# A change to a kernel

A Trainium2 kernel in raw Bass. Each change is traced through the code before it is run; then its result is given, and at the end why.

## The inputs

From the reference program:

~~~python
kernel_name = 'mk_gnn_resnorm_d1_gnn_r8_2c6a2f'
~~~

The reference program's inputs, by name, type and shape:

~~~text
x: float32 [6250, 128]
src: int32 [106250]
dst: int32 [106250]
edge_attr_128: float32 [106250, 128]
L0_gnn_W1_ni: float32 [128, 128]
L0_gnn_W1_nj: float32 [128, 128]
L0_gnn_W1_fij: float32 [128, 128]
L0_gnn_W1_node: float32 [128, 128]
L0_gnn_attn1: float32 [128]
L0_gnn_W2_ni: float32 [128, 128]
L0_gnn_W2_nj: float32 [128, 128]
L0_gnn_W2_fij: float32 [128, 128]
L0_gnn_W2_node: float32 [128, 128]
L0_gnn_attn2: float32 [128]
~~~

## The kernel

This version passes the check below. Parts that the changes do not touch are left out, as marked.

~~~python
import concourse.bass as bass
from concourse import mybir
from contextlib import ExitStack
N, E, D = 6250, 106250, 128
P = 128
TG = 4
GC = 8
GS = 4
AHEAD = 5
WIN = 64
TC = TG * GC
W = TG * P
CH = -(-E // (TC * P))
NT = CH * TC
NG = CH * GC
NS = -(-(N + P) // W)
NP = NS * W
XB = 3
BIG = 1e38
SLOPE = 0.2
EPS = 1e-5
SORTED = "dst lies in [0, N], its padding at N"
class Layer:
    def __init__(self, sem, n, edges_in, proj_dst, table, g2_out):
        self.n = n
        self.edges_in, self.proj_dst, self.table, self.g2_out = edges_in, proj_dst, table, g2_out
        self.loaded = [sem(f"loaded{n}_{g}") for g in range(GS)]
        self.gathered = [[sem(f"gathered{n}_{b}_{g}") for g in range(GC)] for b in range(XB)]
        self.idx_ready = sem(f"idx_ready{n}")
        self.xt_made = sem(f"xt_made{n}")
        self.xt_copied = sem(f"xt_copied{n}")
        self.onehot_made = sem(f"onehot_made{n}")
        self.z_made = sem(f"z_made{n}")
        self.z_copied = sem(f"z_copied{n}")
        self.z_used = sem(f"z_used{n}")
        self.f_made = sem(f"f_made{n}")
        self.score_made = sem(f"score_made{n}")
        self.score_copied = sem(f"score_copied{n}")
        self.g2_made = sem(f"g2_made{n}")
        self.g2_copied = sem(f"g2_copied{n}")
        self.g2_stored = [sem(f"g2_stored{n}_{g}") for g in range(GS)]
        self.soft_pe = sem(f"soft_pe{n}")
        self.soft_dve = sem(f"soft_dve{n}")
        self.soft_act = sem(f"soft_act{n}")
        self.a_made = sem(f"a_made{n}")
        self.num_made = sem(f"num_made{n}")
        self.num_added = sem(f"num_added{n}")
        self.dve_step = sem(f"dve_step{n}")
class Steps:
    def __init__(self, eng, sem):
        self.eng, self.sem, self.base, self.k = eng, sem, 0, 0
    def __call__(self, ins):
        self.k += 1
        ins.then_inc(self.sem, 1)
        self.eng.wait_ge(self.sem, self.base + self.k)
def above(eng, sem, value):
    if not isinstance(value, int) or value > 0:
        eng.wait_ge(sem, value)
def program(nc, eT, xT, xrows, idxT, dstT, dstR, dst8, ends, w_fij1, w_ni1, w_nj1, w_node1, attn1,
            w_fij2, w_ni2, w_nj2, w_node2, attn2, out):
    f32, bf16, i32 = mybir.dt.float32, mybir.dt.bfloat16, mybir.dt.int32
    ALU, ACT = mybir.AluOpType, mybir.ActivationFunctionType
    PE_, DVE_, SP_ = mybir.EngineType.PE, mybir.EngineType.DVE, mybir.EngineType.SP
    proj1 = nc.dram_tensor("proj1", [NP, D], f32, kind="Internal").ap()
    proj2 = nc.dram_tensor("proj2", [NP, D], f32, kind="Internal").ap()
    h0rows = nc.dram_tensor("h0rows", [NP, D], f32, kind="Internal").ap()
    g2T = nc.dram_tensor("g2T", [NG, P, W], f32, kind="Internal").ap()
    relrow = nc.dram_tensor("relrow", [NG, W], bf16, kind="Internal").ap()
    relrow_g = nc.dram_tensor("relrow_g", [NG, W], bf16, kind="Internal").ap()
    ctx = ExitStack()
    with ctx:
        def sb(name, shape, dt=f32):
            return ctx.enter_context(nc.sbuf_tensor(name, shape, dt))
        def pb(name):
            return ctx.enter_context(nc.psum_tensor(name, [P, W], f32))
        def sem(name):
            return ctx.enter_context(nc.semaphore(name))
# ... lines 78 to 80 left out
        ones = sb("ones", [P, P])
        wts = sb("wts", [P, 8, P])
        attn = sb("attn", [P, 2])
        attn_at = sb("attn_at", [P, 2, 2 * TC - 1])
        FIJ, NI, NJ, NODE = 0, 1, 2, 3
# ... lines 86 to 105 left out
        rel8g = sb("rel8g", [NT // 8, 2, W], bf16)
        edge_in = [sb(f"edge_in{g}", [P, W]) for g in range(GS)]
        window = [sb(f"window{g}", [P, TG, P]) for g in range(GS)]
        rel_bc = [sb(f"rel_bc{g}", [P, W], bf16) for g in range(GS)]
        xsrc = [sb(f"xsrc{b}", [P, TC, P]) for b in range(XB)]
        idx_slot = [sb(f"idx_slot{b}", [P, TC], i32) for b in range(XB)]
        xsT = [sb(f"xsT{s}", [P, W]) for s in range(2)]
        onehot = [sb(f"onehot{s}", [P, W]) for s in range(2)]
        zc = [sb(f"zc{s}", [P, W]) for s in range(2)]
        zs = [sb(f"zs{s}", [P, W]) for s in range(2)]
        fT = [sb(f"fT{s}", [P, W]) for s in range(2)]
        g2s = [sb(f"g2s{s}", [P, W]) for s in range(2)]
        amat = [sb(f"amat{s}", [P, TG, P]) for s in range(2)]
        apair = [a[:, :, :].rearrange("p i (h j) -> p (i h) j", j=WIN) for a in amat]
        numT = sb("numT", [P, NP])
        score_sb = sb("score_sb", [TC, P])
        keep = sb("keep", [TC, P + 1])
        pen = sb("pen", [TC, P + 1])
# ... lines 124 to 138 left out
        u3 = sb("u3", [1, TC])
        ecar = sb("ecar", [1, 2])
        cfac = sb("cfac", [1, 1])
        rcol = sb("rcol", [P, TC])
        wcol = sb("wcol", [P, TC + 1])
        relc = sb("relc", [P, TC])
        slab = zc
        natA = [sb(f"natA{s}", [P, TG, P]) for s in range(2)]
        natB = [t[:, :].rearrange("p (b d) -> p b d", b=TG) for t in g2s]
        stats = sb("stats", [P, TG, 6])
        mv = sb("mv", [P, TG, 2])
        std = sb("std", [P, TG])
        rstd = sb("rstd", [P, TG])
        shift = sb("shift", [P, TG])
        bXT, bG2, bSC, bSM = pb("bXT"), pb("bG2"), pb("bSC"), pb("bSM")
        bZ = [pb("bZ0"), pb("bZ1")]
        bAG = [pb("bAG0"), pb("bAG1")]
        END_F, END_B = bSM[0:1, 128:128 + TC], bSM[0:1, 160:160 + TC]
        CD = bSM[0:TC, 192:194]
        SEND_F, SEND_B = bSM[0:1, 224:224 + TC], bSM[0:1, 256:256 + TC]
        SCD = bSM[0:TC, 288:290]
        ACOL, TCOL, CCOL = bSM[:, 320:320 + TC], bSM[:, 352:352 + TC], bSM[:, 384:385]
# ... lines 161 to 167 left out
        rel8_made = sem("rel8_made")
        rel_stored = sem("rel_stored")
        fits_made = sem("fits_made")
        attn_made = sem("attn_made")
        rel_made = sem("rel_made")
        dve_pro = sem("dve_pro")
        L1 = Layer(sem, 1, eT, proj1, xrows, g2T)
        L2 = Layer(sem, 2, g2T, proj2, h0rows, None)
        p_in = [sem("p_in0"), sem("p_in1")]
        p_made = sem("p_made")
        p_copied = sem("p_copied")
        p_stored = [sem("p_stored0"), sem("p_stored1")]
        m_in = [sem("m_in0"), sem("m_in1")]
        m_ht = sem("m_ht")
# ... lines 182 to 189 left out
        e_in = [sem("e_in0"), sem("e_in1")]
# ... lines 191 to 202 left out
        def slabs(eng, body):
            body(0, 0, 0)
            body(1, 1, 0)
            turns = NS // 2 - 1
            with eng.Fori(0, turns) as j:
                body(j * 2 + 2, 0, j + 1)
                body(j * 2 + 3, 1, j + 1)
            for m in range(2 + 2 * turns, NS):
                body(m, m % 2, m // 2)
        @block.sync
        def _(sp):
# ... lines 214 to 219 left out
            def slab_in(arrived, used):
                def body(m, s, r):
                    above(sp, used, m - 1)
                    sp.dma_start(slab[s][:, :], xT[:, bass.ds(m * W, W)]).then_inc(arrived[s], 16)
                return body
            slab_p = slab_in(p_in, p_made)
# ... lines 226 to 232 left out
            def load_layer(L, narrow):
                def first_nodes(row, at, count):
                    _, first = nc.values_load_multi_w_load_instructions(
                        row[0:1, bass.ds(at, count)], engines=(SP_,), min_val=0, max_val=N,
                        skip_runtime_bounds_check_because=SORTED)
                    return first
                def chunk(c):
                    if narrow:
                        first = first_nodes(group_row, c * GC, GC)
                    for g in range(GC):
                        n, q = c * GC + g, g % GS
                        above(sp, L.z_made, n - (GS - 1))
                        above(sp, L.z_used, n - (GS - 1))
                        sp.dma_start(edge_in[q][:, :], L.edges_in[bass.ds(n, 1), :, :].rearrange(
                            "o p w -> (o p) w")).then_inc(L.loaded[q], 16)
                        if narrow:
                            sp.dma_start(rel_bc[q][0:WIN, :], relrow_g[bass.ds(n, 1), :].partition_broadcast(WIN)
                                         ).then_inc(L.loaded[q], 16)
                            sp.dma_start(window[q][0:WIN, 0, :], L.proj_dst[bass.ds(first[g], WIN), :]
                                         ).then_inc(L.loaded[q], 16)
                        else:
                            first = first_nodes(base_row, n * TG, TG)
                            sp.dma_start(rel_bc[q][:, :], relrow[bass.ds(n, 1), :].partition_broadcast(P)
                                         ).then_inc(L.loaded[q], 16)
                            for i in range(TG):
                                sp.dma_start(window[q][:, i, :],
                                             L.proj_dst[bass.ds(first[i], P), :]
                                             ).then_inc(L.loaded[q], 16)
                        if L.g2_out is not None and not (isinstance(c, int) and n < GS):
                            store_g2(L, n - GS, g % 2)
                return chunk
            def store_g2(L, n, s):
                sp.wait_ge(L.g2_copied, n + 1)
                sp.dma_start(L.g2_out[bass.ds(n, 1), :, :].rearrange("o p w -> (o p) w"), g2s[s][:, :]
                             ).then_inc(L.g2_stored[s], 16)
            def layer(L, narrow):
                chunk = load_layer(L, narrow)
                chunk(0)
                with sp.Fori(1, CH) as c:
                    chunk(c)
                if L.g2_out is not None:
                    for n in range(NG - GS, NG):
                        store_g2(L, n, n % 2)
                    for s in range(2):
                        sp.wait_ge(L.g2_stored[s], 16 * (NG // 2))
            sp.wait_ge(fits_made, 1)
            fit = nc.sync.value_load(fits[0:1, 0:1], min_val=0, max_val=1)
            def either(L):
                with sp.If(fit == 1):
                    layer(L, True)
                with sp.Else():
                    layer(L, False)
            for s in range(2):
                sp.wait_ge(p_stored[s], 16 * ((NS + 1 - s) // 2))
            sp.wait_ge(graph_in, 16 * 5)
            either(L1)
            slab_m = slab_in(m_in, m_h0)
            def middle(m, s, r):
                slab_m(m, s, r)
                if not isinstance(m, int) or m >= 1:
                    rows_out(m - 1, 1 - s)
            def rows_out(m, s):
                sp.wait_ge(m_rows_copied, m + 1)
                sp.dma_start(rows4(h0rows, m), natB[s][:, :, :]).then_inc(m_rows_stored[s], 16)
            slabs(sp, middle)
            rows_out(NS - 1, (NS - 1) % 2)
            for s in range(2):
                sp.wait_ge(m_rows_stored[s], 16 * ((NS + 1 - s) // 2))
                sp.wait_ge(m_proj_stored[s], 16 * ((NS + 1 - s) // 2))
            either(L2)
            slab_e = slab_in(e_in, e_y)
            def end(m, s, r):
                slab_e(m, s, r)
                if not isinstance(m, int) or m >= 1:
                    y_out(m - 1, 1 - s)
            def y_out(m, s):
                sp.wait_ge(e_out, m + 1)
                sp.dma_start(rows4(out, m), natA[s][:, :, :]).then_inc(e_stored[s], 16)
# ... lines 311 to 328 left out
            def layer(L):
                def chunk(c, b, again):
                    if again:
                        pool.wait_ge(L.num_made, (c - XB) * GC + 1)
                    nc.gpsimd.tensor_copy(idx_slot[b][:, :], idx_all[:, bass.ds(c * TC, TC)]
                                          ).then_inc(L.idx_ready, 1)
                    pool.wait_ge(L.idx_ready, c + 1)
                    pool.sem_inc(pool_passed, 1)
                    for g in range(GC):
                        if again:
                            pool.wait_ge(L.num_made, (c - XB) * GC + g + 1)
                            pool.sem_inc(pool_passed, 1)
                        for i in range(g * TG, g * TG + TG):
                            pool.indirect_dma_start(
                                xsrc[b][:, i, :], None, L.table,
                                bass.IndirectOffsetOnAxis(ap=idx_slot[b][:, i:i + 1], axis=0)
                            ).then_inc(L.gathered[b][g], 16)
                for c in range(XB):
                    chunk(c, c, False)
                turns = (CH - XB) // XB
                with pool.Fori(0, turns) as j:
                    for b in range(XB):
                        chunk(j * XB + (XB + b), b, True)
                for c in range(XB + turns * XB, CH):
                    chunk(c, c % XB, True)
# ... lines 354 to 358 left out
        def _(act):
            for k, w in enumerate(consts):
                act.dma_start(wts[:, k, :], w).then_inc(const_in, 16)
            act.dma_start(attn[:, 0:1], attn1).then_inc(const_in, 16)
            act.dma_start(attn[:, 1:2], attn2).then_inc(const_in, 16)
            def project(m, s, r):
                act.wait_ge(p_made, m + 1)
                above(act, p_stored[s], r * 16)
                nc.scalar.copy(natA[s][:, :, :].rearrange("p b d -> p (b d)"), bAG[s][:, :]).then_inc(p_copied, 1)
                act.wait_ge(p_copied, m + 1)
                act.dma_start(rows4(proj1, m), natA[s][:, :, :]).then_inc(p_stored[s], 16)
            slabs(act, project)
            def layer(L):
                def slot(c, g, front, soft):
                    n, s = c * GC + g, g % 2
                    if soft and g == 3:
                        act.wait_ge(L.soft_dve, (c - 1) * 6 + 3)
                        nc.scalar.activation(aexp[:, :], seg[:, :], ACT.Exp)
                        nc.scalar.activation(ecar[0:1, 1:2], ecar[0:1, 0:1], ACT.Exp).then_inc(L.soft_act, 1)
                    if front and L.g2_out is not None:
                        act.wait_ge(L.z_made, n + 1)
                        above(act, L.z_used, n - 1)
                        nc.scalar.copy(zc[s][:, :], bZ[s][:, :]).then_inc(L.z_copied, 1)
                    if g == 0 and soft:
                        act.wait_ge(L.score_made, c * GC)
                        above(act, L.soft_dve, (c - 1) * 6 - 3)
                        nc.scalar.copy(score_sb[:, :], bSC[0:TC, 0:P]).then_inc(L.score_copied, 1)
                    if L.g2_out is not None and not (isinstance(c, int) and (n == 0 or n > NG)):
                        q = (g - 1) % 2
                        act.wait_ge(L.g2_made, n)
                        above(act, L.g2_stored[q], (c * (GC // 2) + (g - 1) // 2) * 16)
                        nc.scalar.copy(g2s[q][:, :], bG2[:, :]).then_inc(L.g2_copied, 1)
                    if front and not (isinstance(c, int) and n == NG - 1):
                        copy_rows(n + 1, 1 - s)
                def copy_rows(n, s):
                    act.wait_ge(L.xt_made, n + 1)
                    above(act, L.z_made, n - 1)
                    nc.scalar.copy(xsT[s][:, :], bXT[:, :]).then_inc(L.xt_copied, 1)
                def turn(c, front, soft):
                    for g in range(GC):
                        slot(c, g, front, soft)
                copy_rows(0, 0)
                turn(0, True, False)
                turn(1, True, True)
                with act.Fori(2, CH - 1) as c:
                    turn(c, True, True)
                turn(CH - 1, True, True)
                turn(CH, False, True)
            layer(L1)
            def middle(m, s, r):
                act.wait_ge(m_proj, m + 1)
                above(act, m_proj_stored[s], r * 16)
                nc.scalar.copy(natA[s][:, :, :].rearrange("p b d -> p (b d)"), bAG[s][:, :]
                               ).then_inc(m_proj_copied, 1)
                act.wait_ge(m_proj_copied, m + 1)
                act.dma_start(rows4(proj2, m), natA[s][:, :, :]).then_inc(m_proj_stored[s], 16)
            slabs(act, middle)
            layer(L2)
            def end(m, s, r):
                act.wait_ge(e_var, m + 1)
                nc.scalar.activation(std[:, :], std[:, :], ACT.Sqrt).then_inc(e_std, 1)
                act.wait_ge(e_norm, m + 1)
                above(act, e_stored[s], r * 16)
                for b in range(TG):
                    last = nc.scalar.activation(natA[s][:, b, :], bAG[s][:, b * P:b * P + P], ACT.Identity,
                                                bias=shift[:, b:b + 1], scale=rstd[:, b:b + 1])
                last.then_inc(e_out, 1)
            slabs(act, end)
        @block.tensor
        def _(pe):
            mm, tp = nc.tensor.matmul, nc.tensor.transpose
            pe.wait_ge(const_made, 1)
            pe.wait_ge(const_in, 16 * 10)
            def project(m, s, r):
                pe.wait_ge(p_in[s], (r + 1) * 16)
                above(pe, p_copied, m - 1)
                for b in range(TG):
                    last = mm(bAG[s][:, b * P:b * P + P], slab[s][:, b * P:b * P + P], wts[:, NJ, :],
                              start=True, stop=True)
                last.then_inc(p_made, 1)
            slabs(pe, project)
            def layer(L, narrow):
                ready = 48 if narrow else 96
                fij, ni = wts[:, FIJ, :], wts[:, (L.n - 1) * 4 + NI, :]
                one = L.g2_out is not None
                def transposed_rows(c, g, b, rounds):
                    n, s = c * GC + g, g % 2
                    if g == 0:
                        pe.wait_ge(L.gathered[b][AHEAD], (rounds + 1) * 16 * TG)
                    pe.wait_ge(L.gathered[b][g], (rounds + 1) * 16 * TG)
                    above(pe, L.xt_copied, n)
                    for i in range(TG):
                        last = tp(bXT[:, i * P:i * P + P], xsrc[b][:, g * TG + i, :], ident[:, :])
                    last.then_inc(L.xt_made, 1)
                def z_sum(c, g):
                    n, s, q = c * GC + g, g % 2, g % GS
                    above(pe, L.z_copied if one else L.z_used, n - 1)
                    if one:
                        pe.wait_ge(L.loaded[q], (c * (GC // GS) + g // GS + 1) * ready)
                        mm(bZ[s][:, :], fij, edge_in[q][:, :], start=True, stop=False)
                    else:
                        pe.wait_ge(L.loaded[q], (c * (GC // GS) + g // GS + 1) * ready)
                    pe.wait_ge(L.onehot_made, n + 1)
                    if narrow:
                        mm(bZ[s][:, :], window[q][0:WIN, 0, :], onehot[s][0:WIN, :], start=not one, stop=False)
                    else:
                        for i in range(TG):
                            mm(bZ[s][:, i * P:i * P + P], window[q][:, i, :], onehot[s][:, i * P:i * P + P],
                               start=not one and i == 0, stop=False, skip_group_check=True)
                    pe.wait_ge(L.xt_copied, n + 1)
                    last = mm(bZ[s][:, :], ni, xsT[s][:, :], start=False, stop=True, skip_group_check=not narrow)
                    last.then_inc(L.z_made, 1)
                def scores(c, g):
                    n, s = c * GC + g, g % 2
                    pe.wait_ge(L.f_made, n + 1)
                    if g == 0:
                        above(pe, L.score_copied, c)
                    for i in range(TG):
                        t = g * TG + i
                        last = mm(bSC[0:TC, 0:P], attn_at[:, L.n - 1, TC - 1 - t:2 * TC - 1 - t],
                                  fT[s][:, i * P:i * P + P], start=t == 0, stop=t == TC - 1)
                    last.then_inc(L.score_made, 1)
                    if one:
                        pe.wait_ge(L.z_used, n + 1)
                        above(pe, L.g2_copied, n)
                        mm(bG2[:, :], wts[:, 4 + FIJ, :], zs[s][:, :], start=True, stop=True).then_inc(L.g2_made, 1)
                def partial(k, g, b):
                    n, s = k * GC + g, g % 2
                    if narrow:
                        pe.wait_ge(L.a_made, k * (GC // 2) + g // 2 + 1)
                    else:
                        pe.wait_ge(L.a_made, n + 1)
                    above(pe, L.num_added, n - 1)
                    for i in range(TG):
                        rows = xsrc[b][:, g * TG + i, :]
                        if narrow:
                            last = mm(bAG[s][:, 0:WIN], rows, apair[g // 2 % 2][:, g % 2 * TG + i, :],
                                      start=i == 0, stop=i == TG - 1)
                        else:
                            last = mm(bAG[s][:, i * P:i * P + P], rows, amat[s][:, i, :], start=True, stop=True)
                    last.then_inc(L.num_made, 1)
                def ends_to_row(k, step, f, b):
                    pe.wait_ge(L.soft_dve, k * 6 + step)
                    pe.sem_inc(pe_passed, 1)
                    tp(f, scanF[:, P - 1:P], ident[0:TC, 0:TC])
                    tp(b, scanB[:, 0:1], ident[0:TC, 0:TC]).then_inc(L.soft_pe, 1)
                def row_to_cols(k, step, cols, c_row, d_row):
                    pe.wait_ge(L.soft_dve, k * 6 + step)
                    pe.sem_inc(pe_passed, 1)
                    tp(cols[:, 0:1], c_row[0:1, 0:TC], ident[0:1, 0:1])
                    tp(cols[:, 1:2], d_row[0:1, 0:TC], ident[0:1, 0:1]).then_inc(L.soft_pe, 1)
                def weights_to_cols(k):
                    pe.wait_ge(L.soft_dve, k * 6 + 6)
                    pe.sem_inc(pe_passed, 1)
                    tp(ACOL, aexp[:, :], ident[0:TC, 0:TC])
                    tp(TCOL, seg[:, :], ident[0:TC, 0:TC])
                    mm(CCOL, ones[0:1, :], cfac[0:1, 0:1], start=True, stop=True).then_inc(L.soft_pe, 1)
                def turn(c, b, rounds, has_front, soft, agg, has_next=True):
                    for g in range(GC):
                        if has_front:
                            z_sum(c, g)
                        if g == 0:
                            if soft:
                                scores(c - 1, GC - 1)
                        elif has_front:
                            scores(c, g - 1)
                        if has_front and g < GC - 1:
                            transposed_rows(c, g + 1, b, rounds)
                        elif has_front and has_next:
                            transposed_rows(c + 1, 0, (b + 1) % XB, rounds + (b + 1) // XB)
                        if agg:
                            partial(c - 2, g, (b - 2) % XB)
                        if soft:
                            if g == 1:
                                ends_to_row(c - 1, 1, END_F, END_B)
                            if g == 2:
                                row_to_cols(c - 1, 2, CD, rowC, rowD)
                            if g == 4:
                                ends_to_row(c - 1, 4, SEND_F, SEND_B)
                            if g == 5:
                                row_to_cols(c - 1, 5, SCD, sumC, sumD)
                            if g == 6:
                                weights_to_cols(c - 1)
# ... lines 542 to 553 left out
            def either(L):
                with pe.If(fit == 1):
                    layer(L, True)
                with pe.Else():
                    layer(L, False)
            either(L1)
            def node_sum(made, used, node, m, s):
                above(pe, used, m - 1)
                mm(bZ[s][:, :], node, numT[:, bass.ds(m * W, W)], start=True, stop=True).then_inc(made, 1)
            def middle_rest(m, s):
                pe.wait_ge(m_h0, m + 1)
                above(pe, m_proj_copied, m - 1)
                for b in range(TG):
                    last = mm(bAG[s][:, b * P:b * P + P], zs[s][:, b * P:b * P + P], wts[:, 4 + NJ, :],
                              start=True, stop=True)
                last.then_inc(m_proj, 1)
                bank = (bXT, bG2)[s]
                above(pe, m_rows_copied, m - 1)
                for b in range(TG):
                    last = tp(bank[:, b * P:b * P + P], zs[s][:, b * P:b * P + P], ident[:, :])
                last.then_inc(m_rows, 1)
            def middle(m, s, r):
                node_sum(m_ht, m_h0, wts[:, NODE, :], m, s)
                if not isinstance(m, int) or m >= 1:
                    middle_rest(m - 1, 1 - s)
            pe.wait_ge(L1.num_added, NG)
            slabs(pe, middle)
            middle_rest(NS - 1, (NS - 1) % 2)
            either(L2)
            def end_rest(m, s):
                pe.wait_ge(e_y, m + 1)
                above(pe, e_out, m - 1)
                for b in range(TG):
                    last = tp(bAG[s][:, b * P:b * P + P], zs[s][:, b * P:b * P + P], ident[:, :])
                last.then_inc(e_rows, 1)
            def end(m, s, r):
                node_sum(e_ht, e_y, wts[:, 4 + NODE, :], m, s)
                if not isinstance(m, int) or m >= 1:
                    end_rest(m - 1, 1 - s)
            pe.wait_ge(L2.num_added, NG)
            slabs(pe, end)
            end_rest(NS - 1, (NS - 1) % 2)
        @block.vector
        def _(dve):
# ... lines 598 to 612 left out
            step(v.tensor_reduce(widest[0:1, :], span[0:1, :], mybir.AxisListType.X, ALU.max))
            v.tensor_scalar(fits[0:1, 0:1], widest[0:1, :], WIN - 0.5, None, ALU.is_lt).then_inc(fits_made, 1)
            v.memset(cont[:, :], 0.0)
            v.memset(whole[:, :], 0.0)
# ... lines 617 to 619 left out
            step(v.tensor_tensor(whole[0:1, 0:NT], base_row[0:1, :], last_row[0:1, :], ALU.is_equal))
            v.tensor_tensor(keepA[0:1, 1:NT + 1], cont[0:1, 1:NT + 1], whole[0:1, 0:NT], ALU.mult)
            step(v.tensor_tensor(keepE[0:1, :], cont[0:1, :], whole[0:1, :], ALU.mult))
            v.tensor_scalar(penC[0:1, :], cont[0:1, :], BIG, -BIG, ALU.mult, ALU.add)
            v.tensor_scalar(penA[0:1, :], keepA[0:1, :], BIG, -BIG, ALU.mult, ALU.add)
            step(v.tensor_scalar(penE[0:1, :], keepE[0:1, :], BIG, -BIG, ALU.mult, ALU.add))
            dve.wait_ge(iota_made, 3)
            dve.wait_ge(const_in, 16 * 10)
            v.memset(attn_at[:, :, :], 0.0).then_inc(attn_made, 1)
            dve.wait_ge(attn_made, 1)
            v.tensor_copy(attn_at[:, :, TC - 1], attn[:, :]).then_inc(attn_made, 1)
            dve.wait_ge(fits_made, 1)
            fit = v.value_load(fits[0:1, 0:1], min_val=0, max_val=1)
            def layer(L, narrow):
                one = L.g2_out is not None
                step = Steps(dve, L.dve_step)
                ready = 48 if narrow else 96
                cols = lambda a: a[:, :].rearrange("p (n i) -> p n i", i=TG if narrow else 1)
                v.tensor_tensor(cols(rel_col), cols(dst_col), cols(base_all)[:, :, 0:1].broadcast_to(
                    tuple(cols(dst_col).shape)), ALU.subtract)
                v.memset(rowC[:, :], -BIG)
# ... lines 641 to 643 left out
                def masks(k):
                    d = dst_rows[:, k, :]
                    v.tensor_tensor(keep[:, 1:P], d[:, 1:P], d[:, 0:P - 1], ALU.is_equal)
                    v.tensor_tensor(isF[:, :], d, d[:, 0:1].broadcast_to((TC, P)), ALU.is_equal)
                    step(v.tensor_tensor(isL[:, :], d, d[:, P - 1:P].broadcast_to((TC, P)), ALU.is_equal))
                    v.tensor_scalar(pen[:, 1:P], keep[:, 1:P], BIG, -BIG, ALU.mult, ALU.add)
                    v.tensor_scalar(penF[:, :], isF[:, :], BIG, -BIG, ALU.mult, ALU.add)
                    step(v.tensor_scalar(penL[:, :], isL[:, :], BIG, -BIG, ALU.mult, ALU.add))
                def row_maxima(k):
                    dve.wait_ge(L.score_copied, k + 1)
                    v.tensor_tensor_scan(scanF[:, :], pen[:, 0:P], score_sb[:, :], -BIG, ALU.add, ALU.max)
                    step(v.tensor_tensor_scan(scanB[:, ::-1], pen[:, P:0:-1], score_sb[:, ::-1], -BIG, ALU.add, ALU.max))
                    v.tensor_tensor(seg[:, :], scanF[:, :], scanB[:, :], ALU.max).then_inc(L.soft_dve, 1)
                def chain(k, at, ends_f, ends_b, from_before, row, back, pa, pe_, pc, op0, op1, last):
                    dve.wait_ge(L.soft_pe, k * 5 + at - 1)
# ... lines 659 to 678 left out
                def row_sums(k):
                    dve.wait_ge(L.soft_act, k + 1)
                    v.tensor_tensor_scan(scanF[:, :], keep[:, 0:P], aexp[:, :], 0.0, ALU.mult, ALU.add)
                    step(v.tensor_tensor_scan(scanB[:, ::-1], keep[:, P:0:-1], aexp[:, ::-1], 0.0, ALU.mult, ALU.add))
                    step(v.tensor_tensor(seg[:, :], scanF[:, :], aexp[:, :], ALU.subtract))
                    v.tensor_tensor(seg[:, :], seg[:, :], scanB[:, :], ALU.add).then_inc(L.soft_dve, 1)
                def normalise(k):
                    dve.wait_ge(L.soft_pe, k * 5 + 4)
# ... lines 687 to 693 left out
                def weight_cols(k):
                    dve.wait_ge(L.soft_pe, k * 5 + 5)
                    v.tensor_copy(relc[:, :], rel_col[:, bass.ds(k * TC, TC)])
                    v.tensor_copy(wcol[:, TC:TC + 1], CCOL)
                    step(v.reciprocal(rcol[:, :], TCOL))
                    step(v.tensor_tensor(wcol[:, 0:TC], ACOL, rcol[:, :], ALU.mult))
                def rescale(base):
                    col = numT[:, bass.ds(base, 1)]
                    step(v.tensor_scalar(col, col, wcol[:, TC:TC + 1], None, ALU.mult))
                def weighted_onehot(k, g):
                    n, s = k * GC + g, g % 2
                    if narrow:
                        a, both = apair[g // 2 % 2], (P, 2 * TG, WIN)
                        of = lambda cols: cols[:, g * TG:(g + 2) * TG].unsqueeze(2).broadcast_to(both)
                        above(dve, L.num_made, n - 2)
                        step(v.tensor_tensor(a, iota_row[:, 0:WIN].unsqueeze(1).broadcast_to(both), of(relc),
                                             ALU.is_equal))
                        v.tensor_tensor(a, a, of(wcol), ALU.mult).then_inc(L.a_made, 1)
                        return
                    above(dve, L.num_made, n - 1)
                    for i in range(TG):
                        t = g * TG + i
                        last = v.tensor_scalar(amat[s][:, i, :], iota_row[:, :], relc[:, t:t + 1], wcol[:, t:t + 1],
                                               ALU.is_equal, ALU.mult)
                    last.then_inc(L.a_made, 1)
                def add_sums(n, g, node=None):
                    nodes = [node] if narrow else first_nodes(base_row, n * TG, TG)
                    dve.wait_ge(L.num_made, n + 1)
# ... lines 722 to 730 left out
                def first_nodes(row, at, count):
                    _, vals = nc.values_load_multi_w_load_instructions(
                        row[0:1, bass.ds(at, count)], engines=(DVE_,), min_val=0, max_val=N,
                        skip_runtime_bounds_check_because=SORTED)
                    return vals
                def one_hot(c, g):
                    n, s, q, w = c * GC + g, g % 2, g % GS, WIN if narrow else P
                    dve.wait_ge(L.loaded[q], (c * (GC // GS) + g // GS + 1) * ready)
                    above(dve, L.z_made, n - 1)
                    v.tensor_scalar(onehot[s][0:w, :], rel_bc[q][0:w, :], iota_col[0:w, 0:1], None,
                                    ALU.is_equal).then_inc(L.onehot_made, 1)
                def turn(c, front, soft, agg):
                    early = isinstance(c, int) and c == 2
                    if agg:
                        if narrow:
                            nodes = ([None] * TG + list(first_nodes(group_row, 0, GC)) if early else
                                     first_nodes(group_row, c * GC - (2 * GC + TG), GC + TG))[TG - 1:]
                        else:
                            nodes = [None] + list(first_nodes(group_row, c * GC - 2 * GC, TG)) + [None] * GC
                    for g in range(GC):
                        n, s, q = c * GC + g, g % 2, g % GS
                        if front and not (isinstance(c, int) and n == NG - 1):
                            one_hot(c, g + 1)
                        if soft:
                            if g == 0:
                                masks(c - 1)
                            if g == 1:
                                row_maxima(c - 1)
                            if g == 2:
                                dve.wait_ge(L.soft_dve, (c - 1) * 6 + 1)
                                chain(c - 1, 2, END_F, END_B, None, rowC, rowD, penA, penE, penC,
                                      ALU.add, ALU.max, -BIG)
                            if g == 3:
                                subtract_maxima(c - 1)
                            if g == 4:
                                row_sums(c - 1)
                            if g == 5:
                                dve.wait_ge(L.soft_dve, (c - 1) * 6 + 4)
                                chain(c - 1, 4, SEND_F, SEND_B, ecar[0:1, 1:2], sumC, sumD, keepA, keepE, cont,
                                      ALU.mult, ALU.add, 0.0)
                            if g == 6:
                                normalise(c - 1)
                        if agg:
                            if not (early and g == 0):
                                add_sums((c - 2) * GC + g - 1, (g - 1) % 2, nodes[g])
                            if g == 0:
                                rescale(nodes[1])
                            if not narrow:
                                weighted_onehot(c - 2, g)
                            elif g % 2 == 1 and g < GC - 1:
                                weighted_onehot(c - 2, g + 1)
                        if soft and g == GC - 1:
                            weight_cols(c - 1)
                            if narrow:
                                weighted_onehot(c - 1, 0)
                        if front:
                            if one:
                                dve.wait_ge(L.z_copied, n + 1)
                            else:
                                dve.wait_ge(L.z_made, n + 1)
                                v.tensor_tensor(zs[s][:, :], bZ[s][:, :], edge_in[q][:, :], ALU.add
                                                ).then_inc(L.z_used, 1)
                                dve.wait_ge(L.z_used, n + 1)
                            z = (zc if one else zs)[s]
                            above(dve, L.score_made, n - 1)
                            v.scalar_tensor_tensor(fT[s][:, :], z[:, :], SLOPE, z[:, :], ALU.mult, ALU.max
                                                   ).then_inc(L.f_made, 1)
                            if one:
                                above(dve, L.g2_made, n - 1)
                                v.scalar_tensor_tensor(zs[s][:, :], z[:, :], 0.0, edge_in[q][:, :],
                                                       ALU.max, ALU.add).then_inc(L.z_used, 1)
                one_hot(0, 0)
                for c in range(3):
                    turn(c, True, c >= 1, c >= 2)
                start, step.k = step.k, 0
                with dve.Fori(0, CH - 4) as j:
                    step.base = j * STEPS[narrow] + start
# ... lines 808 to 810 left out
                turn(CH - 1, True, True, True)
                turn(CH, False, True, True)
                turn(CH + 1, False, False, True)
                add_sums(NG - 1, 1, first_nodes(group_row, NG - TG, TG)[TG - 1])
            def either(L):
                with dve.If(fit == 1):
                    layer(L, True)
                with dve.Else():
                    layer(L, False)
            either(L1)
            def middle(m, s, r):
                dve.wait_ge(m_in[s], (r + 1) * 16)
                dve.wait_ge(m_ht, m + 1)
                above(dve, m_rows, m - 1)
                v.scalar_tensor_tensor(zs[s][:, :], bZ[s][:, :], 0.0, slab[s][:, :], ALU.max, ALU.add
                                       ).then_inc(m_h0, 1)
                dve.wait_ge(m_rows, m + 1)
                above(dve, m_rows_stored[s], r * 16)
                v.tensor_copy(natB[s][:, :, :].rearrange("p b d -> p (b d)"), (bXT, bG2)[s][:, :]
                              ).then_inc(m_rows_copied, 1)
            slabs(dve, middle)
            v.memset(numT[:, :], 0.0).then_inc(m_zero, 1)
            dve.wait_ge(m_zero, 1)
            either(L2)
            order = Steps(dve, e_dve)
            def y_sum(m, s, r):
                dve.wait_ge(e_in[s], (r + 1) * 16)
                dve.wait_ge(e_ht, m + 1)
                above(dve, e_rows, m - 1)
                v.scalar_tensor_tensor(zs[s][:, :], slab[s][:, :], 2.0, bZ[s][:, :], ALU.mult, ALU.add
                                       ).then_inc(e_y, 1)
            def moments(m, s):
# ... lines 843 to 850 left out
                order(last)
                v.tensor_scalar(std[:, :], mv[:, :, 1], EPS, None, ALU.add).then_inc(e_var, 1)
                above(dve, e_out, m)
                dve.wait_ge(e_std, m + 1)
# ... lines 855 to 857 left out
            def end(m, s, r):
                y_sum(m, s, r)
                if not isinstance(m, int) or m >= 1:
                    moments(m - 1, 1 - s)
            slabs(dve, end)
            moments(NS - 1, (NS - 1) % 2)
END_STEPS = 3
STEPS = {True: 22, False: 42}
def kernel(**inputs):
# ... lines 867 to 895 left out
    args = {n: nc.dram_tensor(n, a.shape, _mybir.dt.from_np(a.dtype), kind="ExternalInput").ap()
            for n, a in arrays.items()}
    out = nc.dram_tensor("out", (N, D), _mybir.dt.from_np(x.dtype), kind="ExternalOutput").ap()
# ... lines 899 to 902 left out
~~~

## The check

Each version is built for the chip and then run in the instruction-level simulator with its race detector on. The run must end, and the outputs must be finite and agree with the reference within bounds. A version can fail by a data race, a semaphore race, a deadlock, NaN or inf, wrong values, a read of memory that it has not written, or a refusal by the build. The simulator fills memory that was never written with NaN and refuses most reads of bytes that still belong to an earlier tile.

## Change 1, to the kernel above

~~~diff
--- before.py
+++ after.py
@@ -21,9 +21,9 @@
 EPS = 1e-5
 SORTED = "dst lies in [0, N], its padding at N"
 class Layer:
-    def __init__(self, sem, n, edges_in, proj_dst, table, g2_out):
+    def __init__(self, sem, n, edges_in, proj_dst, table, h1_out):
         self.n = n
-        self.edges_in, self.proj_dst, self.table, self.g2_out = edges_in, proj_dst, table, g2_out
+        self.edges_in, self.proj_dst, self.table, self.h1_out = edges_in, proj_dst, table, h1_out
         self.loaded = [sem(f"loaded{n}_{g}") for g in range(GS)]
         self.gathered = [[sem(f"gathered{n}_{b}_{g}") for g in range(GC)] for b in range(XB)]
         self.idx_ready = sem(f"idx_ready{n}")
@@ -32,13 +32,11 @@
         self.onehot_made = sem(f"onehot_made{n}")
         self.z_made = sem(f"z_made{n}")
         self.z_copied = sem(f"z_copied{n}")
-        self.z_used = sem(f"z_used{n}")
         self.f_made = sem(f"f_made{n}")
         self.score_made = sem(f"score_made{n}")
         self.score_copied = sem(f"score_copied{n}")
-        self.g2_made = sem(f"g2_made{n}")
-        self.g2_copied = sem(f"g2_copied{n}")
-        self.g2_stored = [sem(f"g2_stored{n}_{g}") for g in range(GS)]
+        self.h1_made = sem(f"h1_made{n}")
+        self.h1_stored = [sem(f"h1_stored{n}_{g}") for g in range(GS)]
         self.soft_pe = sem(f"soft_pe{n}")
         self.soft_dve = sem(f"soft_dve{n}")
         self.soft_act = sem(f"soft_act{n}")
@@ -64,7 +62,7 @@
     proj1 = nc.dram_tensor("proj1", [NP, D], f32, kind="Internal").ap()
     proj2 = nc.dram_tensor("proj2", [NP, D], f32, kind="Internal").ap()
     h0rows = nc.dram_tensor("h0rows", [NP, D], f32, kind="Internal").ap()
-    g2T = nc.dram_tensor("g2T", [NG, P, W], f32, kind="Internal").ap()
+    h1T = nc.dram_tensor("h1T", [NG, P, W], f32, kind="Internal").ap()
     relrow = nc.dram_tensor("relrow", [NG, W], bf16, kind="Internal").ap()
     relrow_g = nc.dram_tensor("relrow_g", [NG, W], bf16, kind="Internal").ap()
     ctx = ExitStack()
@@ -112,9 +110,8 @@
         xsT = [sb(f"xsT{s}", [P, W]) for s in range(2)]
         onehot = [sb(f"onehot{s}", [P, W]) for s in range(2)]
         zc = [sb(f"zc{s}", [P, W]) for s in range(2)]
-        zs = [sb(f"zs{s}", [P, W]) for s in range(2)]
+        h1 = [sb(f"h1_{s}", [P, W]) for s in range(GS)]
         fT = [sb(f"fT{s}", [P, W]) for s in range(2)]
-        g2s = [sb(f"g2s{s}", [P, W]) for s in range(2)]
         amat = [sb(f"amat{s}", [P, TG, P]) for s in range(2)]
         apair = [a[:, :, :].rearrange("p i (h j) -> p (i h) j", j=WIN) for a in amat]
         numT = sb("numT", [P, NP])
@@ -142,15 +139,15 @@
         rcol = sb("rcol", [P, TC])
         wcol = sb("wcol", [P, TC + 1])
         relc = sb("relc", [P, TC])
-        slab = zc
+        slab, zs = zc, h1[0:2]
         natA = [sb(f"natA{s}", [P, TG, P]) for s in range(2)]
-        natB = [t[:, :].rearrange("p (b d) -> p b d", b=TG) for t in g2s]
+        natB = [t[:, :].rearrange("p (b d) -> p b d", b=TG) for t in h1[2:4]]
         stats = sb("stats", [P, TG, 6])
         mv = sb("mv", [P, TG, 2])
         std = sb("std", [P, TG])
         rstd = sb("rstd", [P, TG])
         shift = sb("shift", [P, TG])
-        bXT, bG2, bSC, bSM = pb("bXT"), pb("bG2"), pb("bSC"), pb("bSM")
+        bXT, bX2, bSC, bSM = pb("bXT"), pb("bX2"), pb("bSC"), pb("bSM")
         bZ = [pb("bZ0"), pb("bZ1")]
         bAG = [pb("bAG0"), pb("bAG1")]
         END_F, END_B = bSM[0:1, 128:128 + TC], bSM[0:1, 160:160 + TC]
@@ -171,8 +168,8 @@
         attn_made = sem("attn_made")
         rel_made = sem("rel_made")
         dve_pro = sem("dve_pro")
-        L1 = Layer(sem, 1, eT, proj1, xrows, g2T)
-        L2 = Layer(sem, 2, g2T, proj2, h0rows, None)
+        L1 = Layer(sem, 1, eT, proj1, xrows, h1T)
+        L2 = Layer(sem, 2, h1T, proj2, h0rows, None)
         p_in = [sem("p_in0"), sem("p_in1")]
         p_made = sem("p_made")
         p_copied = sem("p_copied")
@@ -242,7 +239,8 @@
                     for g in range(GC):
                         n, q = c * GC + g, g % GS
                         above(sp, L.z_made, n - (GS - 1))
-                        above(sp, L.z_used, n - (GS - 1))
+                        if L.h1_out is not None:
+                            above(sp, L.h1_made, n - (GS - 1))
                         sp.dma_start(edge_in[q][:, :], L.edges_in[bass.ds(n, 1), :, :].rearrange(
                             "o p w -> (o p) w")).then_inc(L.loaded[q], 16)
                         if narrow:
@@ -258,23 +256,23 @@
                                 sp.dma_start(window[q][:, i, :],
                                              L.proj_dst[bass.ds(first[i], P), :]
                                              ).then_inc(L.loaded[q], 16)
-                        if L.g2_out is not None and not (isinstance(c, int) and n < GS):
-                            store_g2(L, n - GS, g % 2)
+                        if L.h1_out is not None and not (isinstance(c, int) and n < GS):
+                            store_h1(L, n - GS, q)
                 return chunk
-            def store_g2(L, n, s):
-                sp.wait_ge(L.g2_copied, n + 1)
-                sp.dma_start(L.g2_out[bass.ds(n, 1), :, :].rearrange("o p w -> (o p) w"), g2s[s][:, :]
-                             ).then_inc(L.g2_stored[s], 16)
+            def store_h1(L, n, q):
+                sp.wait_ge(L.h1_made, n + 1)
+                sp.dma_start(L.h1_out[bass.ds(n, 1), :, :].rearrange("o p w -> (o p) w"), h1[q][:, :]
+                             ).then_inc(L.h1_stored[q], 16)
             def layer(L, narrow):
                 chunk = load_layer(L, narrow)
                 chunk(0)
                 with sp.Fori(1, CH) as c:
                     chunk(c)
-                if L.g2_out is not None:
+                if L.h1_out is not None:
                     for n in range(NG - GS, NG):
-                        store_g2(L, n, n % 2)
-                    for s in range(2):
-                        sp.wait_ge(L.g2_stored[s], 16 * (NG // 2))
+                        store_h1(L, n, n % GS)
+                    for q in range(GS):
+                        sp.wait_ge(L.h1_stored[q], 16 * (NG // GS))
             sp.wait_ge(fits_made, 1)
             fit = nc.sync.value_load(fits[0:1, 0:1], min_val=0, max_val=1)
             def either(L):
@@ -375,19 +373,16 @@
                         act.wait_ge(L.soft_dve, (c - 1) * 6 + 3)
                         nc.scalar.activation(aexp[:, :], seg[:, :], ACT.Exp)
                         nc.scalar.activation(ecar[0:1, 1:2], ecar[0:1, 0:1], ACT.Exp).then_inc(L.soft_act, 1)
-                    if front and L.g2_out is not None:
+                    if front:
                         act.wait_ge(L.z_made, n + 1)
-                        above(act, L.z_used, n - 1)
+                        above(act, L.f_made, n - 1)
+                        if L.h1_out is not None:
+                            above(act, L.h1_made, n - 1)
                         nc.scalar.copy(zc[s][:, :], bZ[s][:, :]).then_inc(L.z_copied, 1)
                     if g == 0 and soft:
                         act.wait_ge(L.score_made, c * GC)
                         above(act, L.soft_dve, (c - 1) * 6 - 3)
                         nc.scalar.copy(score_sb[:, :], bSC[0:TC, 0:P]).then_inc(L.score_copied, 1)
-                    if L.g2_out is not None and not (isinstance(c, int) and (n == 0 or n > NG)):
-                        q = (g - 1) % 2
-                        act.wait_ge(L.g2_made, n)
-                        above(act, L.g2_stored[q], (c * (GC // 2) + (g - 1) // 2) * 16)
-                        nc.scalar.copy(g2s[q][:, :], bG2[:, :]).then_inc(L.g2_copied, 1)
                     if front and not (isinstance(c, int) and n == NG - 1):
                         copy_rows(n + 1, 1 - s)
                 def copy_rows(n, s):
@@ -439,8 +434,7 @@
             slabs(pe, project)
             def layer(L, narrow):
                 ready = 48 if narrow else 96
-                fij, ni = wts[:, FIJ, :], wts[:, (L.n - 1) * 4 + NI, :]
-                one = L.g2_out is not None
+                fij, ni = wts[:, (L.n - 1) * 4 + FIJ, :], wts[:, (L.n - 1) * 4 + NI, :]
                 def transposed_rows(c, g, b, rounds):
                     n, s = c * GC + g, g % 2
                     if g == 0:
@@ -452,19 +446,16 @@
                     last.then_inc(L.xt_made, 1)
                 def z_sum(c, g):
                     n, s, q = c * GC + g, g % 2, g % GS
-                    above(pe, L.z_copied if one else L.z_used, n - 1)
-                    if one:
-                        pe.wait_ge(L.loaded[q], (c * (GC // GS) + g // GS + 1) * ready)
-                        mm(bZ[s][:, :], fij, edge_in[q][:, :], start=True, stop=False)
-                    else:
-                        pe.wait_ge(L.loaded[q], (c * (GC // GS) + g // GS + 1) * ready)
+                    above(pe, L.z_copied, n - 1)
+                    pe.wait_ge(L.loaded[q], (c * (GC // GS) + g // GS + 1) * ready)
+                    mm(bZ[s][:, :], fij, edge_in[q][:, :], start=True, stop=False)
                     pe.wait_ge(L.onehot_made, n + 1)
                     if narrow:
-                        mm(bZ[s][:, :], window[q][0:WIN, 0, :], onehot[s][0:WIN, :], start=not one, stop=False)
+                        mm(bZ[s][:, :], window[q][0:WIN, 0, :], onehot[s][0:WIN, :], start=False, stop=False)
                     else:
                         for i in range(TG):
                             mm(bZ[s][:, i * P:i * P + P], window[q][:, i, :], onehot[s][:, i * P:i * P + P],
-                               start=not one and i == 0, stop=False, skip_group_check=True)
+                               start=False, stop=False, skip_group_check=True)
                     pe.wait_ge(L.xt_copied, n + 1)
                     last = mm(bZ[s][:, :], ni, xsT[s][:, :], start=False, stop=True, skip_group_check=not narrow)
                     last.then_inc(L.z_made, 1)
@@ -478,10 +469,6 @@
                         last = mm(bSC[0:TC, 0:P], attn_at[:, L.n - 1, TC - 1 - t:2 * TC - 1 - t],
                                   fT[s][:, i * P:i * P + P], start=t == 0, stop=t == TC - 1)
                     last.then_inc(L.score_made, 1)
-                    if one:
-                        pe.wait_ge(L.z_used, n + 1)
-                        above(pe, L.g2_copied, n)
-                        mm(bG2[:, :], wts[:, 4 + FIJ, :], zs[s][:, :], start=True, stop=True).then_inc(L.g2_made, 1)
                 def partial(k, g, b):
                     n, s = k * GC + g, g % 2
                     if narrow:
@@ -567,7 +554,7 @@
                     last = mm(bAG[s][:, b * P:b * P + P], zs[s][:, b * P:b * P + P], wts[:, 4 + NJ, :],
                               start=True, stop=True)
                 last.then_inc(m_proj, 1)
-                bank = (bXT, bG2)[s]
+                bank = (bXT, bX2)[s]
                 above(pe, m_rows_copied, m - 1)
                 for b in range(TG):
                     last = tp(bank[:, b * P:b * P + P], zs[s][:, b * P:b * P + P], ident[:, :])
@@ -631,7 +618,7 @@
             dve.wait_ge(fits_made, 1)
             fit = v.value_load(fits[0:1, 0:1], min_val=0, max_val=1)
             def layer(L, narrow):
-                one = L.g2_out is not None
+                one = L.h1_out is not None
                 step = Steps(dve, L.dve_step)
                 ready = 48 if narrow else 96
                 cols = lambda a: a[:, :].rearrange("p (n i) -> p n i", i=TG if narrow else 1)
@@ -784,21 +771,14 @@
                             if narrow:
                                 weighted_onehot(c - 1, 0)
                         if front:
-                            if one:
-                                dve.wait_ge(L.z_copied, n + 1)
-                            else:
-                                dve.wait_ge(L.z_made, n + 1)
-                                v.tensor_tensor(zs[s][:, :], bZ[s][:, :], edge_in[q][:, :], ALU.add
-                                                ).then_inc(L.z_used, 1)
-                                dve.wait_ge(L.z_used, n + 1)
-                            z = (zc if one else zs)[s]
+                            dve.wait_ge(L.z_copied, n + 1)
                             above(dve, L.score_made, n - 1)
-                            v.scalar_tensor_tensor(fT[s][:, :], z[:, :], SLOPE, z[:, :], ALU.mult, ALU.max
+                            v.scalar_tensor_tensor(fT[s][:, :], zc[s][:, :], SLOPE, zc[s][:, :], ALU.mult, ALU.max
                                                    ).then_inc(L.f_made, 1)
                             if one:
-                                above(dve, L.g2_made, n - 1)
-                                v.scalar_tensor_tensor(zs[s][:, :], z[:, :], 0.0, edge_in[q][:, :],
-                                                       ALU.max, ALU.add).then_inc(L.z_used, 1)
+                                above(dve, L.h1_stored[q], (c * (GC // GS) + g // GS) * 16)
+                                v.scalar_tensor_tensor(h1[q][:, :], zc[s][:, :], 0.0, edge_in[q][:, :],
+                                                       ALU.max, ALU.add).then_inc(L.h1_made, 1)
                 one_hot(0, 0)
                 for c in range(3):
                     turn(c, True, c >= 1, c >= 2)
@@ -826,7 +806,7 @@
                                        ).then_inc(m_h0, 1)
                 dve.wait_ge(m_rows, m + 1)
                 above(dve, m_rows_stored[s], r * 16)
-                v.tensor_copy(natB[s][:, :, :].rearrange("p b d -> p (b d)"), (bXT, bG2)[s][:, :]
+                v.tensor_copy(natB[s][:, :, :].rearrange("p b d -> p (b d)"), (bXT, bX2)[s][:, :]
                               ).then_inc(m_rows_copied, 1)
             slabs(dve, middle)
             v.memset(numT[:, :], 0.0).then_inc(m_zero, 1)
~~~

### Trace

1. Hunks in order.
- `Layer`: `g2_out` becomes `h1_out`; `z_used`, `g2_made`, `g2_copied` go; `h1_made` and `h1_stored[0..3]` come.
- DRAM `g2T` becomes `h1T`, same shape.
- SBUF: `zs` (2) and `g2s` (2) become `h1` (4 tiles of [P, W]); `zs = h1[0:2]`, `natB` views `h1[2:4]`; `slab` stays `zc`.
- PSUM: `bG2` becomes `bX2`.
- SP: the load waits, the `store_h1` slots and the final waits.
- ACT: the copy `bZ` to `zc` runs in both layers; the `g2s` copy goes.
- PE: `fij` is chosen per layer; `z_sum` always starts with the `fij` matmul; the `bG2` matmul goes.
- DVE: `f` always reads `zc`; layer 1 writes `h1[q]`; the layer-2 add goes.
- Middle: the `bG2` name is replaced at both uses.

2. Constants: CH = 26, NG = 208, NS = 13. SBUF for the four [P, W] tiles is unchanged (2+2 against 4), and the PSUM bank count stays at eight. No name `z_used` or `g2_*` remains in the printed lines after the diff.

3. Arithmetic. The old layer 1 stored W_fij2 applied to h1, and layer 2 added it to `bZ`. The new layer 1 stores `max(zc,0)+edge_in` itself, and layer 2 runs `mm(bZ[s], fij, edge_in[q], start=True, stop=False)` with `wts[:, 4 + FIJ, :]`. That is the same linear map. The full-width `start=True` is first on the bank, and the later ones have `start=False`. By the Trainium skill's PSUM page, the first clears the bits and the rest add, in narrow and wide mode alike. The sums agree.

4. Is `edge_in[q]` overwritten too early? Load n waits `z_made >= n-3`, so PE has read group n-4. In layer 1 `h1_made >= n-3` covers DVE's read of the same group. In layer 2 DVE no longer reads `edge_in`, so dropping the second wait removes no reader. `rel_bc` is covered because PE waited `onehot_made` before `z_made`. Closed for n = 4, 100 and 207.

5. Is the `h1[q]` slot reused under its store? For n = 0..3 DVE waits for 0. For n = 4 it waits `h1_stored[0] >= 16`, and for n = 207 `h1_stored[3] >= (25*2+1)*16 = 816`, which is 51 earlier stores. SP issues store n-4 in slot n after `wait_ge(L.h1_made, n-3)`. Store n cannot start until `h1` n is made, which itself waited for store n-4. Each semaphore therefore has one DMA in flight, and partial increments cannot meet a later wait. The last four stores use q = 0..3, and each queue totals 208/4 = 52, matching `16 * (NG // GS)`.

6. Could that wait close a cycle? DVE at n needs store n-4. SP reaches it after load n, which needs z of n-4 and `h1` of n-4, both earlier work. The row reads for SP registers come from SBUF rows that were ready beforehand. No cycle appears.

7. ACT's copy in layer 2. At n it waits `z_made >= n+1` and `f_made >= n-1`; in layer 1 also `h1_made >= n-1`. So both readers of `zc[s]` from n-2 are finished. PE refills `bZ[s]` after `z_copied >= n-1`. DVE's `f` waits `z_copied >= n+1`. For n = 0 and 1 nothing earlier in the layer needs guarding. At n = 207, parity 1 waits for 206 completions of `f`, that is through 205. The DVE operands are one SBUF tile used twice, and ACT may read PSUM. The order of `slot` is the one layer 1 has: exponentials at g == 3 need `soft_dve`, which comes from DVE work before that slot's `f`. No new circular wait.

8. `f_made` and `z_copied` are each incremented by one engine only, so their counts are met by one prefix. No semaphore race appears.

9. Border layer 1 to middle. SP waits all four `h1_stored` before its `slab_m` loads. That implies 208 completions of `h1` and, with ACT's `f_made` guard and DVE's FIFO queue, earlier readers of `zc`. DVE writes `zs` = `h1[0:2]` and `natB` = `h1[2:4]` only after `m_in`, so those stores have landed. PE reaches the middle after `num_added >= 208`.

10. Border middle to layer 2. ACT's first write of `zc[0]` follows layer-2 `z_made >= 1`. PE issued that after `middle_rest(NS - 1)` waited `m_h0 >= 13`, so every DVE read of `slab` is over. `bZ[0]` is free by the same wait. `h1` is idle in layer 2, and `natB` stores are waited by SP before `either(L2)`.

11. Border layer 2 to end. `slab` is `zc`, and layer 2 now writes `zc` until n = 207. The printed SP layer 2 ends after `z_made >= 204`, with no closing wait since `h1_out` is None. `slab_in` has no wait for m = 0 and 1. Can `slab[0]` be loaded while ACT still copies group 206? The printed text would allow it if the loads followed directly. However, the call that issues the loads is not printed; lines 311 to 328 hold it and whatever stands just before it. PE and its middle show a wait placed exactly there: `pe.wait_ge(L1.num_added, NG)` directly before `slabs(pe, middle)`. The question stays open, since no printed line orders the load and no printed line issues it.

12. On the other engines that border holds. DVE waited `z_copied >= 208` before its last `f`, and PE's `num_added >= 208` follows it, so `node_sum` may rewrite `bZ`. `zs` is rewritten after `e_in` and `e_ht`, long after PE's middle reads.

13. The `bX2` bank is first written in the middle by the transposes and read after `m_rows`. Step counts are untouched, because none of the changed DVE instructions goes through `step`, so `STEPS` still holds.

14. Weighing: all rings, banks, counts and formulas traced close. The riskiest access is SP's first `slab_e` load into `zc`, where a data race would occur if nothing unprinted precedes it; its issue point is in left-out lines, so a fault is not shown. For the new accesses inside the layers, `above(act, L.f_made, n - 1)` with `h1_made` closes the `zc` reuse. The forecast is a pass, with a data race at the end phase as the chief alternative.

Verdict before the run: it passes the check (chance of passing: 62 in 100).

### Result

The version failed with a data race.

~~~text
RaceCondition: Single-core race (core 0)
WRITE(zc0) without proper synchronization with prior op READ(zc0) which is DVE instruction #3896, but this WRITE is only synchronized with DVE instructions through #3894. The current op is SDMA packets on HWDGE queue of SP (qSPDynamicHW) engines 0,1,2,3,4,5,6,7,8,9,10,11,12,13,14,15 (#1503 on engine 0).
Prior Instruction I-17992 : DVE TensorScalarPtr wait:S[score_made2]>=201 out=[dt.float32@fT0_set:[[512, 128], [1, 512]]] in=[dt.float32@zc0_set:[[512, 128], [1, 512]], 0.2, dt.float32@zc0_set:[[512, 128], [1, 512]]] op0=AluOpType.mult reverse0=False op1=AluOpType.max reverse1=False apply_transpose=False is_tensor_scalar_addr=False is_scalar_tensor_tensor=True is_tensor_tensor_scan=False negate_second_output=False  update:S[f_made2]++1
Current Instruction I-2109 :  SP DMACopy out=[dt.float32@zc0_set:[[512, 128], [1, 512]]] in=[dt.float32@xT_set:[[6656, 128], [1, 512]]] queue=qSPDynamicHW mode=Copy oob_is_err=True cce_op=AluOpType.bypass single_packet=False ant_dge_precooked=True  update:S[e_in0]+=16
~~~

## Trying a fix

Step 11 left this hazard open. The SP load from `xT` with `e_in0` overwrites `zc0`; DVE #3896, waiting `score_made2 >= 201`, is `f` of group 202, and SP's order reaches only #3894. SP needs all 208 `f_made` counts, hence also ACT's copies, before `slab_e`.

~~~diff
--- before.py
+++ after.py
@@ -299,4 +299,5 @@
                 sp.wait_ge(m_proj_stored[s], 16 * ((NS + 1 - s) // 2))
             either(L2)
+            sp.wait_ge(L2.f_made, NG)
             slab_e = slab_in(e_in, e_y)
             def end(m, s, r):
~~~

`L2.f_made` reaches 208 after DVE's last read of either `zc` tile. Each `f` waited for ACT's `z_copied`, so the writes are covered as well. Only DVE raises the count, once per group, and layer 2 needs nothing from SP after its last load, so no cycle arises. The middle border already waits for `h1_stored`. The remaining risk is a later fault in the end phase that this race hid. Chance of passing: 93 in 100.

The patched version passed the check.

The run confirms that this one wait on SP removes the race and that none shows after it; the patched version was not run on a chip. It cures the fault and keeps the whole change. "SP needs all 208" is one too many for the first load: `zc0` is last read by `f` of group 206, so 207 counts would do there, and only the load at m = 1 needs 208. The overlap of the first load with group 207 is given up.

## Why change 1 failed

The rule that decides is that engines are ordered only by semaphores, from the Trainium skill's architecture page. Before the change nothing in layer 2 touched `zc`: DVE added `bZ` and `edge_in` into `zs` and took `f` from that. So `slab = zc` was free for the end phase, and `above(sp, used, m - 1)` could ask for nothing at m = 0 and 1.

A chip would be exposed too: the load may replace rows that `f` still reads, or later ACT copies may overwrite the slab (not run).

The trace in hindsight. Step 11 found the exact load, "Can `slab[0]` be loaded while ACT still copies group 206?", and the missing wait, then left the question open because an order might stand in lines not printed. Step 14 turned that into a pass. Printed code argued against such an order: in the passing kernel layer 2 leaves `zc` alone, so no wait on its users was needed there, and no hunk of the change adds one on SP. The PE line `pe.wait_ge(L1.num_added, NG)` was no evidence for SP, since it guards what PE itself goes on to use, such as `numT`.

The step also stopped at ACT's group 206. Carrying SP's last wait, `z_made >= 204`, back through PE would have shown an earlier exposed access. Before its `z_sum` of group 203 PE has waited for `f` only through group 201, in `scores` of 201, and its waits on `z_copied`, `onehot_made` and `xt_copied` need no later `f`. So DVE's read of group 202 is already unordered. Steps 3 and 5, on the sums and the `h1` slots, hold.

To carry over. When a change makes a phase use a buffer that was idle there and that the next phase reuses under an alias, compare the next phase's first unguarded writes with the waits that their issuing engine has already made, and count which of the new readers and writers those waits cover.
